# A change to a kernel

A Trainium2 kernel in raw Bass. Each change is traced through the code before it is run; then its result is given, and at the end why.

## The inputs

From the reference program:

~~~python
kernel_name = 'mk_prb_d1_jaxref_r4_5c1961'
~~~

The reference program's inputs, by name, type and shape:

~~~text
L0_attn_hidden_states: float32 [4, 1024, 256]
L0_attn_attn_norm_w: float32 [256]
L0_attn_Wq: float32 [256, 128]
L0_attn_Wk: float32 [256, 128]
L0_attn_Wv: float32 [256, 256]
L0_attn_Wg: float32 [256, 256]
L0_attn_Wgk1: float32 [256, 16]
L0_attn_Wgk2: float32 [16, 128]
L0_attn_bgk2: float32 [128]
L0_attn_gnorm_w: float32 [64]
L0_attn_Wo: float32 [256, 256]
L0_attn_mlp_norm_w: float32 [256]
L0_attn_W_gate: float32 [256, 704]
L0_attn_W_up: float32 [256, 704]
L0_attn_W_down: float32 [704, 256]
L0_ffn_norm_scale: float32 [256]
L0_ffn_w_router: float32 [8, 256]
L0_ffn_w_up: float32 [8, 1408, 256]
L0_ffn_w_down: float32 [8, 256, 704]
~~~

## The kernel

This version passes the check below. Parts that the changes do not touch are left out, as marked.

~~~python
from contextlib import ExitStack
import concourse.bass as bass
from concourse import mybir
ALU = mybir.AluOpType
ACT = mybir.ActivationFunctionType
AX = mybir.AxisListType.X
RMAX = bass.bass_isa.ReduceOp.max
F32 = mybir.dt.float32
F32R = mybir.dt.float32r
F16 = mybir.dt.float16
I32 = mybir.dt.int32
P = 128
U = 4
# ... lines 14 to 16 left out
class Tile:
    def __init__(self, h, q):
        self.h, self.q = h, q
        self.i = h * U + q
    def back(self, k):
        d = (self.q - k) // U
        return Tile(self.h + d if d else self.h, (self.q - k) % U)
def wait(eng, sem, value):
    if isinstance(value, int) and value <= 0:
        return
    eng.wait_ge(sem, value)
def rep(ap, axis, n):
    a = ap.unsqueeze(axis)
    shape = list(a.shape)
    shape[axis] = n
    return a.to_broadcast(shape)
def program(nc, x, wqk, wvg, wgk1t, wgk2, bgk2, gnw, anw, mnw, fnw, wr, wo, wup, wdn, out):
    NTOK, D = x.shape
    NT = NTOK // P
    KD = D // P
    E = wr.shape[2]
# ... lines 38 to 43 left out
    R = E + 1
# ... lines 45 to 48 left out
    MT = (NTOK * TOPK + E * (P - 1)) // P
    TT = NT + MT
# ... lines 51 to 57 left out
    meta = nc.dram_tensor("meta", (NSLOT, 2), I32, kind="Internal").ap()
    with ExitStack() as ctx:
# ... lines 60 to 62 left out
        def sem(name):
            if name not in made:
                made[name] = ctx.enter_context(nc.semaphore(name))
            return made[name]
# ... lines 67 to 74 left out
        scores = sb("scores", [P, NT, E])
        ids = sb("ids", [P, TT], I32)
        tab = sb("tab", [P, TT, 3])
        etab = sb("etab", [P, TT], I32)
# ... lines 79 to 84 left out
        ids2 = sb("ids2", [P, TT], I32)
# ... lines 86 to 114 left out
        def over(name, shape, dt=F32):
# ... lines 116 to 136 left out
        xin = over("xin", [P, U, D])
# ... lines 138 to 187 left out
        oh1 = over("oh1", [P, NT, E])
        oh2 = over("oh2", [P, NT, E])
        ohs = over("ohs", [P, NT, E])
        sc2 = over("sc2", [P, NT, E])
        ex = over("ex", [P, NT, E])
        m1 = over("m1", [P, NT])
        m2 = over("m2", [P, NT])
# ... lines 195 to 197 left out
        em2 = over("em2", [P, NT])
# ... lines 199 to 211 left out
        NCST = 14 + 4 + NH + 7
        def part(r, first, n, p=P):
            return wall[0:p, bass.ds(r, 1), first:first + n].rearrange("p o n -> p (o n)")
        def up_ap(e, lo, k):
# ... lines 216 to 224 stand in the diff
            for q in range(U):
                step(E - 1, q, (E - 1) * U + q, E, False)
            for i in range(NT, NT + 2 * U):
                step(i // U, i % U, i)
            last = (TT - 1) // U
            with eng.Fori(E + 2, last) as h:
                for q in range(U):
                    step(h, q, (E + 2) * U + q)
            for i in range(last * U, TT + tail):
                step(i // U, i % U, i)
        block = ctx.enter_context(nc.Block())
        wsem = sem("weights_loaded")
        def phase1_done(eng):
            eng.wait_ge(sem("wo_done"), NT)
            eng.wait_ge(sem("n_ready"), NT)
            eng.wait_ge(sem("og1_ready"), NT)
            eng.wait_ge(sem("base_ready"), NT)
            for s in range(2):
                eng.wait_ge(sem(f"row_out{s}"), 16 * NT // 2)
                eng.wait_ge(sem(f"n_out{s}"), 16 * NT // 2)
# ... lines 245 to 250 stand in the diff
                (w1r[:, :, CR:CO], wr.rearrange("k p n -> p k n")),
                (w1r[:, :, CO:NC1], wo.rearrange("k p n -> p k n")),
                (gk1_sb[:], wgk1t), (gk2_sb[:], wgk2), (bgk[:], bgk2),
                (anw_sb[:], anw), (fnw_sb[:], fnw), (mnw_sb[:], mnw),
                (gnw_sb[0:dv, :], gnw), (gnw_sb[dv:2 * dv, :], gnw),
            ):
                sp.dma_start(dst, src).then_inc(wsem, 16)
            sp.dma_start(stage_u[:], wup[0].rearrange("k p n -> p k n")).then_inc(sem("stage_u_in"), 16)
            sp.dma_start(stage_d[:, 0:KH - 1, :], wdn[0, 0:(KH - 1) * P, :].rearrange("(c p) n -> p c n", p=P)).then_inc(sem("stage_d_in"), 16)
# ... lines 260 to 269 stand in the diff
                if i + 2 < NT:
                    load(t.back(-2))
                if 0 <= i - 1 < NT:
                    sp.wait_ge(sem("xr_ready"), l.i + 1)
                    sp.dma_start(rows[bass.ds(l.i * P, P), :], xr[:, l.q % 2, :]).then_inc(sem(f"row_out{l.q % 2}"), 16)
                d = l.back(4)
                if 0 <= i - 5 < NT:
                    sp.wait_ge(sem("n_ready"), d.i + 1)
                    sp.dma_start(rows[bass.ds(d.i * P + ROW2, P), :], n_sb[:, d.q % 2, :]).then_inc(sem(f"n_out{d.q % 2}"), 16)
                    sp.wait_ge(sem("base_ready"), d.i + 1)
                    sp.dma_start(out[bass.ds(d.i * P, P), :], b_sb[:, d.q % 2, :]).then_inc(sem(f"base_out{d.q % 2}"), 16)
            def dense(t, free=True):
                if free:
                    sp.wait_ge(sem("xt_done"), t.i - U + 1)
                sp.dma_start(xg[:, t.q, :], rows[bass.ds(t.i * P + ROW2, P), :]).then_inc(sem(f"x_den{t.q}"), 16)
            def weights_up(e):
                sp.wait_ge(sem("up_lo"), 2 * e)
                sp.dma_start(stage_u[:], wup[bass.ds(e, 1), :, :, :].rearrange("o k p n -> p (o k) n")).then_inc(sem("stage_u_in"), 16)
            def weights_dn(e):
# ... lines 289 to 296 stand in the diff
                for q in range(U):
                    body(h, q, 2 * U + q)
            weights_up(1)
            weights_dn(1)
            sp.wait_ge(sem("n_out0"), 16 * U // 2)
            sp.wait_ge(sem("n_out1"), 16 * U // 2)
            for q in range(U):
                dense(Tile(0, q), False)
            for i in range(NT - U, NT + 5):
                body(i // U, i % U, i)
            sp.wait_ge(sem("n_out0"), 16 * NT // 2)
            sp.wait_ge(sem("n_out1"), 16 * NT // 2)
            def group(h):
                dense(Tile(h + 1, 0))
                dense(Tile(h + 1, 1))
                weights_up(h + 2)
                dense(Tile(h + 1, 2))
                weights_dn(h + 2)
                dense(Tile(h + 1, 3))
            group(0)
            with sp.Fori(1, E - 1) as h:
                group(h)
            for q in range(U):
                sp.wait_ge(sem(f"meta_out{q}"), 16 * NT * TOPK // U)
            sp.dma_start(meta_sb[:], meta.rearrange("(j p) c -> p j c", p=P)).then_inc(sem("meta_in"), 16)
        @block.gpsimd
        def _(pool):
            g = nc.gpsimd
            g.memset(ident[:], 0.0).then_inc(sem("cst"), 1)
            g.memset(ones[:], 1.0).then_inc(sem("cst"), 1)
            g.memset(smask[:], 1.0).then_inc(sem("cst"), 1)
            g.memset(hmask[:], 0.0).then_inc(sem("cst"), 1)
            g.memset(keep[:], 1.0).then_inc(sem("cst"), 1)
            g.memset(ken[:], 0.0).then_inc(sem("cst"), 1)
            g.memset(tst[:], 0.0).then_inc(sem("cst"), 1)
            g.memset(fac[:], 0.0).then_inc(sem("cst"), 1)
            g.memset(zm[:], 1.0).then_inc(sem("cst"), 1)
            g.memset(half[:], -0.5).then_inc(sem("cst"), 1)
# ... lines 335 to 339 left out
            pool.wait_ge(sem("cst"), 10)
            g.dma_start(meta.rearrange("(j p) c -> p j c", p=P), padm[:]).then_inc(sem("added"), 16)
            g.memset(stage_d[HT:P, KH - 1, :], 0.0).then_inc(sem("cst"), 1)
            pool.wait_ge(sem("cst"), 11)
            g.affine_select(out=ident[:], in_=ident[:], compare_op=ALU.not_equal, fill=1.0, base=0,
                            pattern=[[-1, P]], channel_multiplier=1).then_inc(sem("cst"), 1)
            g.affine_select(out=tri[:], in_=ones[:], compare_op=ALU.is_gt, fill=0.0, base=0,
                            pattern=[[1, P]], channel_multiplier=-1).then_inc(sem("cst"), 1)
            g.affine_select(out=cmask[:], in_=ones[:], compare_op=ALU.is_ge, fill=0.0, base=0,
                            pattern=[[1, P]], channel_multiplier=-1).then_inc(sem("cst"), 1)
            pool.wait_ge(sem("cst"), 14)
            g.memset(cmask[0:CH, CH:P], 0.0).then_inc(sem("cst"), 1)
            pool.wait_ge(sem("cst"), 15)
            g.memset(smask[:, 0:P:CH], 0.0).then_inc(sem("cst"), 1)
            g.memset(keep[:, 0:NT + 1:BT], 0.0).then_inc(sem("cst"), 1)
            g.memset(zm[:, :, 0:1], 0.0).then_inc(sem("cst"), 1)
            for h in range(NH):
                pool.wait_ge(sem("cst"), 18 + h)
                g.memset(hmask[h * dk:(h + 1) * dk, h:h + 1], 1.0).then_inc(sem("cst"), 1)
            pool.wait_ge(sem("cst"), 18 + NH)
            g.iota(iota_e[:], pattern=[[1, E]], base=0, channel_multiplier=0, allow_small_or_imprecise_dtypes=True).then_inc(sem("cst"), 1)
            g.iota(iota_e8[:], pattern=[[1, E]], base=E, channel_multiplier=0, allow_small_or_imprecise_dtypes=True).then_inc(sem("cst"), 1)
            g.iota(iota_r[:], pattern=[[1, E]], base=1, channel_multiplier=0, allow_small_or_imprecise_dtypes=True).then_inc(sem("cst"), 1)
            g.iota(iota_j[:], pattern=[[P, MT]], base=0, channel_multiplier=0, allow_small_or_imprecise_dtypes=True).then_inc(sem("cst"), 1)
            g.iota(ids2[:, 0:NT], pattern=[[P, NT]], base=0, channel_multiplier=1).then_inc(sem("cst"), 1)
            g.memset(etab[:, 0:NT], 0).then_inc(sem("cst"), 1)
            g.iota(pairs[:, :, :, 0], pattern=[[P, NT], [0, TOPK]], base=0, channel_multiplier=1).then_inc(sem("cst"), 1)
            def allreduce(col):
                g.partition_all_reduce(am[:, col:col + 1], pr[:, col:col + 1], P, RMAX).then_inc(sem("am_up" if col == 0 else "am_dn"), 1)
            def body(h, q, i):
                t = Tile(h, q)
                S = i < NT
                l = t.back(1)
                a, c, d = l.back(1), l.back(3), l.back(4)
                if 0 <= i - 4 < NT:
                    pool.wait_ge(sem("rh_ready"), c.i + 1)
                    wait(pool, sem("og1_ready"), c.i)
                    g.tensor_tensor(rhp[:], rh[:], half[:], ALU.pow).then_inc(sem("rhp_ready"), 1)
                if 0 <= i - 5 < NT:
                    pool.wait_ge(sem("s2e_ready"), d.i + 1)
                    wait(pool, sem("n_ready"), d.i - 1)
                    g.tensor_tensor(r2[:, d.q % 2:d.q % 2 + 1], s2e[:, d.q % 2:d.q % 2 + 1], half[:, 0:1], ALU.pow).then_inc(sem("r2_ready"), 1)
                if 0 <= i - 4 < NT:
                    pool.wait_ge(sem("og1_ready"), c.i + 1)
                    wait(pool, sem("t2_done"), c.i - 1)
                    g.tensor_tensor(og[:, c.q % 2, :], og1[:], gs[:, c.q % 2, :], ALU.mult).then_inc(sem("og_ready"), 1)
                if 0 <= i - 5 < NT:
                    pool.wait_ge(sem("x2_ready"), d.i + 1)
                    wait(pool, sem(f"base_out{(d.q + 1) % 2}"), 8 * (d.i - 1 - (d.q + 1) % 2) + 16)
                    g.tensor_tensor(b_sb[:, d.q % 2, :], x2[:, d.q % 2, :], xs[:, d.q, :], ALU.add).then_inc(sem("base_ready"), 1)
                if S:
                    pool.wait_ge(sem("ve_ready"), 2 * t.i + 2)
                    wait(pool, sem("xr_ready"), t.i - 1)
                    g.tensor_tensor(sd[:, q % 2, :], ve[:], half[:, 0:2], ALU.pow).then_inc(sem("sd_ready"), 1)
                if 0 <= i - 1 < NT:
                    pool.wait_ge(sem("xn_ready"), l.i + 1)
                    wait(pool, sem("base_ready"), l.i - U + 1)
                    g.tensor_tensor(xs[:, l.q, :], xin[:, l.q, :], xn[:, l.q, :], ALU.add).then_inc(sem("xs_ready"), 1)
                if 0 <= i - 2 < NT:
                    pool.wait_ge(sem("qe_ready"), a.i + 1)
                    wait(pool, sem("a_done"), a.i - 1)
# ... lines 401 to 407 stand in the diff
                    allreduce(1)
# ... lines 409 to 420 stand in the diff
                def scales():
                    g.tensor_copy(tabslot[:, x_.q, :], tab[:, bass.ds(x_.i, 1), :].rearrange("p o c -> p (o c)")).then_inc(sem("tab_ready"), 1)
# ... lines 423 to 428 stand in the diff
                    g.tensor_copy(idslot[:, w.q, 1:2], ids2[:, bass.ds(w.i, 1)]).then_inc(sem("sid_ready"), 1)
                if i == NT:
                    scales()
                    pool.wait_ge(sem("ids_full"), 2)
                if NT <= i < TT:
                    wait(pool, sem("xt_done"), t.i - 3)
# ... lines 435 to 440 stand in the diff
                        wait(pool, sem(f"meta_out{q}"), (h - 1) * 16 * TOPK)
                    for k in range(TOPK):
                        g.tensor_copy(ptok[:, r, k, :], pairs[:, bass.ds(m_.i, 1), k, :].rearrange("p o c -> p (o c)")).then_inc(sem("pt_ready"), 1)
                        g.tensor_copy(pslot[:, r, k:k + 1], slot_i[:, bass.ds(m_.i, 1), k]).then_inc(sem("pt_ready"), 1)
                if places:
                    pool.wait_ge(sem("pt_ready"), (t.i - U + 1 + (i - NT + U + 1) * (len(places) == 2)) * 2 * TOPK)
                if add:
# ... lines 448 to 454 stand in the diff
                                         in_offset=bass.IndirectOffsetOnAxis(ap=idslot[:, q, 0:1], axis=0)).then_inc(sem(f"x_gat{q}"), 16)
                if add:
                    g.indirect_dma_start(out=out, out_offset=bass.IndirectOffsetOnAxis(ap=idslot[:, w.q, 1:2], axis=0),
                                         in_=yo[:, w.q, :], in_offset=None, bounds_check=NTOK - 1, oob_is_err=False,
                                         compute_op=ALU.add).then_inc(sem("added"), 16)
                for m_, r in places:
                    for k in range(TOPK):
                        g.indirect_dma_start(out=meta, out_offset=bass.IndirectOffsetOnAxis(ap=pslot[:, r, k:k + 1], axis=0),
                                             in_=ptok[:, r, k, :], in_offset=None).then_inc(sem(f"meta_out{q}"), 16)
                if e is not None and q in (1, 2):
                    n = q - 1
                    pool.wait_ge(sem("pr_up" if n == 0 else "pr_dn"), e + 1)
# ... lines 467 to 473 stand in the diff
            s = nc.scalar
            act.preload_act_table_set("natural_log_exp_and_others")
            for k in range(KD):
                act.wait_ge(sem("w1_scaled"), k + 1)
# ... lines 478 to 484 left out
            def body(h, q, i):
                t = Tile(h, q)
# ... lines 487 to 495 left out
                if 0 <= i - 5 < NT:
                    act.wait_ge(sem("x2_ready"), d.i + 1)
                    s.activation(sq2[:], x2[:, dp, :], ACT.Square, accum_out=s2[:, dp:dp + 1]).then_inc(sem("s2_ready"), 1)
                if A:
# ... lines 500 to 502 left out
                    s.activation(e1[:], au[:], ACT.Exp, scale=-1.0).then_inc(sem("e1_ready"), 1)
# ... lines 504 to 519 left out
                if A:
                    wait(act, sem("lg_ready"), a.i)
                    s.activation(eg[:], bank[2][:, DV:2 * DV], ACT.Exp, scale=-1.0).then_inc(sem("eg_ready"), 1)
# ... lines 523 to 525 left out
                if A:
                    act.wait_ge(sem("bs_ready"), a.i + 1)
                    wait(act, sem("st_steps"), 5 * (a.i - 1))
                    s.activation(eb[:, ap, :], bs[:], ACT.Exp, scale=GSCALE).then_inc(sem("eb_ready"), 1)
                    wait(act, sem("ke_ready"), a.i)
                    s.activation(enb[:], bs[:], ACT.Exp, scale=-GSCALE).then_inc(sem("enb_ready"), 1)
# ... lines 532 to 537 left out
                    wait(act, sem(f"n_out{1 - dp}"), 8 * (d.i - 1 - (1 - dp)) + 16)
                    s.activation(n_sb[:, dp, :], x2[:, dp, :], ACT.Copy, scale=r2[:, dp:dp + 1]).then_inc(sem("n_ready"), 1)
                if A:
                    act.wait_ge(sem("lg_ready"), a.i + 1)
                    wait(act, sem("gs_ready"), a.i)
# ... lines 543 to 562 stand in the diff
                if 0 <= i - 2 < TT:
                    act.wait_ge(sem("ht_done"), d.i + 1)
                    wait(act, sem("dn_done"), d.i)
                    s.activation(hT_h[:, 0:4, :].rearrange("p c n -> p (c n)"), bank[5][:], ACT.Copy).then_inc(sem("hth_ready"), 1)
                    s.activation(hT_h[:, 4, :], bank[6][:, 0:P], ACT.Copy).then_inc(sem("hth_ready"), 1)
                    s.activation(hT_h[0:HT, 5, :], bank[6][0:HT, P:2 * P], ACT.Copy).then_inc(sem("hth_ready"), 1)
                if 0 <= i - 3 < TT:
                    act.wait_ge(sem("dn_done"), y.i + 1)
                    wait(act, sem("added"), 16 * (y.i - 2))
                    s.activation(yo[:, y.q, :], bank[7][:, 0:D], ACT.Copy, scale=tabslot[:, y.q, 2:3]).then_inc(sem("y_ready"), 1)
                if i < TT:
                    act.wait_ge(sem("xt_done"), t.i + 1)
                    wait(act, sem("up_done"), 3 * (t.i - 1))
                    s.activation(xT_h[:, q % 2].rearrange("p k n -> p (k n)"), bank[0][:, 0:D], ACT.Copy, scale=XS).then_inc(sem("xth_ready"), 1)
                if 0 <= i - 1 < TT:
                    act.wait_ge(sem("tab_ready"), u.i + 1)
                    for n, (o, w) in enumerate(SL):
                        act.wait_ge(sem("up_done"), 3 * u.i + n + 1)
# ... lines 581 to 593 stand in the diff
            v = nc.vector
            dve.wait_ge(wsem, 16 * 12)
            dve.wait_ge(sem("gk_done"), 2)
            for k in range(KD):
# ... lines 598 to 606 left out
            for k in range(KD):
                dve.wait_ge(sem("w1_hi"), k + 1)
                v.tensor_tensor(w1l[:, k, :], w1r[:, k, :], w1h[:, k, :].bitcast(F32), ALU.subtract).then_inc(sem("w1_lo"), 1)
            dve.wait_ge(sem("cst"), NCST)
            def amax_up(e, n):
                dve.wait_ge(sem("stage_u_in"), (e + 1) * 16)
                v.tensor_reduce(pm[:], stage_u[:], AX, ALU.max, apply_absolute_value=True).then_inc(sem("pm_steps"), 1)
                dve.wait_ge(sem("pm_steps"), 2 * e + 1)
                v.tensor_tensor(pmn[:], pm[:], nabs[:, n, :], ALU.mult).then_inc(sem("pm_steps"), 1)
                dve.wait_ge(sem("pm_steps"), 2 * e + 2)
                v.tensor_reduce(pr[:, 0:1], pmn[:], AX, ALU.max).then_inc(sem("pr_up"), 1)
# ... lines 618 to 620 left out
            def scale_up(e, nw):
# ... lines 622 to 626 left out
                v.tensor_scalar(ext[:, 0, bass.ds(e, 1)], amg[:, 0:1], 1.0 / (WS * XS), None, ALU.mult).then_inc(n, 1)
                dve.wait_ge(n, 3 * e + 3)
                v.tensor_scalar(fu[:], nw[:], ia[:, 0:1], WS, ALU.mult, ALU.mult).then_inc(sem("fu_ready"), 1)
                v.tensor_scalar(ext[:, 1, bass.ds(e, 1)], ia[:, 0:1], 0.5 / (WS * XS), None, ALU.mult).then_inc(sem("kap_ready"), 1)
            def scale_dn(e):
# ... lines 632 to 639 left out
                v.tensor_scalar(ext[:, 2, bass.ds(e, 1)], am2[:], amg[:, 1:2], 2.0 / WS, ALU.mult, ALU.mult).then_inc(n, 1)
            def lo_up(e, k):
                dve.wait_ge(sem("up_hi"), 2 * e + k + 1)
                v.scalar_tensor_tensor(up_ap(e, 1, k), stage_u[:, k, :], fu[:, k:k + 1], up_ap(e, 0, k), ALU.mult, ALU.subtract).then_inc(sem("up_lo"), 1)
            def lo_dn(e):
                dve.wait_ge(sem("dn_hi"), e + 1)
                v.scalar_tensor_tensor(dn_ap(e, 1), stage_d[:].rearrange("p c n -> p (c n)"), fd[:], dn_ap(e, 0), ALU.mult, ALU.subtract).then_inc(sem("dn_lo"), 1)
            def body(h, q, i):
                t = Tile(h, q)
# ... lines 649 to 653 left out
                if C:
                    dve.wait_ge(sem("sq_ready"), c.i + 1)
                    v.tensor_reduce(ss[:], sq[:].rearrange("p (h e) -> p h e", h=NH), AX, ALU.add).then_inc(sem("ss_ready"), 1)
                    dve.wait_ge(sem("ss_ready"), c.i + 1)
                    wait(dve, sem("rhp_ready"), c.i)
                    v.tensor_scalar(rh[:], ss[:], 1.0 / dv, 1e-6, ALU.mult, ALU.add).then_inc(sem("rh_ready"), 1)
                if 0 <= i - 1 < NT:
# ... lines 661 to 663 left out
                    v.tensor_scalar(xr[:, lp, :], xin[:, l.q, :], mv[:, lp, 0:1], sd[:, lp, 1:2], ALU.subtract, ALU.mult).then_inc(sem("xr_ready"), 1)
                if 0 <= i - 5 < NT:
# ... lines 666 to 668 left out
                    v.tensor_tensor(x2[:, dp, :], bank[7][:, 0:D], xn[:, d.q, :], ALU.add).then_inc(sem("x2_ready"), 1)
                if 0 <= i - 1 < NT:
                    wait(dve, sem("x2_ready"), l.i - U + 1)
                    wait(dve, sem("xs_ready"), l.i - U + 1)
                    v.tensor_scalar(xn[:, l.q, :], xin[:, l.q, :], mv[:, lp, 0:1], sd[:, lp, 0:1], ALU.subtract, ALU.mult).then_inc(sem("xn_ready"), 1)
                if B:
                    dve.wait_ge(sem("sig_ready"), b.i + 1)
                    wait(dve, sem("og_ready"), b.i - 1)
                    v.tensor_tensor(gs[:, bp, :], bank[2][:, DV:2 * DV], sig[:], ALU.mult).then_inc(sem("gs_ready"), 1)
                if C:
                    dve.wait_ge(sem("rhp_ready"), c.i + 1)
                    wait(dve, sem("og_ready"), c.i)
                    v.tensor_tensor(og1[:].rearrange("p (h e) -> p h e", h=NH), bank[5][:, 0:DV].rearrange("p (h e) -> p h e", h=NH),
                                    rep(rhp[:], 2, dv), ALU.mult).then_inc(sem("og1_ready"), 1)
                if 0 <= i - 5 < NT:
                    dve.wait_ge(sem("s2_ready"), d.i + 1)
                    wait(dve, sem("r2_ready"), d.i - 1)
                    v.tensor_scalar(s2e[:, dp:dp + 1], s2[:, dp:dp + 1], 1.0 / D, 1e-6, ALU.mult, ALU.add).then_inc(sem("s2e_ready"), 1)
                if S:
                    k = sem("ln_steps")
                    dve.wait_ge(sem(f"x_in{q}"), 16 * h + 16)
                    v.bn_stats(st[:], xin[:, q, :]).then_inc(k, 1)
                    dve.wait_ge(k, 2 * t.i + 1)
                if B:
# ... lines 693 to 695 left out
                    v.scalar_tensor_tensor(sbd[:, 0], rep(tst[:], 1, NH), fac[:], rep(hmask[:], 2, dv), ALU.mult, ALU.mult).then_inc(n, 1)
                if S:
                    v.bn_aggr(mv[:, q % 2, :], st[:]).then_inc(k, 1)
                if B:
                    dve.wait_ge(sem("a_done"), b.i + 1)
                    wait(dve, sem("o_done"), b.i)
                    v.tensor_tensor(at[:], bank[3][:].rearrange("p (h n) -> p h n", h=NH), rep(cmask[:], 1, NH), ALU.mult).then_inc(sem("at_ready"), 1)
                    dve.wait_ge(sem("m_done"), b.i + 1)
                    dve.wait_ge(n, 5 * b.i + 1)
                    v.scalar_tensor_tensor(tst[:], tst[:], fac[:], bank[4][:, 0:dv], ALU.mult, ALU.add).then_inc(n, 1)
                if B:
                    dve.wait_ge(n, 5 * b.i + 2)
                    v.scalar_tensor_tensor(sbd[:, 1], rep(tst[:], 1, NH), eb[:, bp, CH - 1:CH], rep(hmask[:], 2, dv), ALU.mult, ALU.mult).then_inc(n, 1)
                if S:
                    dve.wait_ge(k, 2 * t.i + 2)
                    wait(dve, sem("sd_ready"), t.i)
                    v.tensor_scalar(ve[:, 0:1], mv[:, q % 2, 1:2], 1e-5, None, ALU.add).then_inc(sem("ve_ready"), 1)
                    v.tensor_scalar(ve[:, 1:2], mv[:, q % 2, 1:2], 1.0 + 1e-6, 1e-11, ALU.mult, ALU.add).then_inc(sem("ve_ready"), 1)
                if A:
                    dve.wait_ge(sem("qk_done"), a.i + 1)
                    dve.wait_ge(sem("au_ready"), a.i + 1)
                    v.tensor_scalar(mu[:], bank[1][:, 0:P], bgk[:], 0.0, ALU.add, ALU.min).then_inc(sem("mu_ready"), 1)
                    v.tensor_copy(scores[:, bass.ds(a.i, 1), :].rearrange("p o e -> p (o e)"), bank[1][:, 3 * P:3 * P + E]).then_inc(sem("sc_ready"), 1)
                if B:
                    dve.wait_ge(n, 5 * b.i + 3)
                    v.scalar_tensor_tensor(tst[:], tst[:], eb[:, bp, CH - 1:CH], bank[4][:, dv:2 * dv], ALU.mult, ALU.add).then_inc(n, 1)
                    v.tensor_tensor(fac[:], eb[:, bp, P - 1:P], keep[:, bass.ds(b.i + 1, 1)], ALU.mult).then_inc(n, 1)
                if A:
                    dve.wait_ge(sem("le_ready"), a.i + 1)
                    dve.wait_ge(sem("mu_ready"), a.i + 1)
                    v.tensor_tensor(gl[:], mu[:], le[:], ALU.subtract).then_inc(sem("gl_ready"), 1)
                    dve.wait_ge(sem("gl_ready"), a.i + 1)
                    wait(dve, sem("enb_ready"), a.i)
                    v.tensor_tensor_scan(bs[:], smask[:], gl[:], 0.0, ALU.mult, ALU.add).then_inc(sem("bs_ready"), 1)
                if C:
                    dve.wait_ge(sem("oh_ready"), c.i + 1)
                    v.tensor_tensor(ol_[:].rearrange("p k n -> p (k n)"), bank[6][:, 0:D],
                                    oh_[:].rearrange("p k n -> p (k n)").bitcast(F32), ALU.subtract).then_inc(sem("ol_ready"), 1)
                if 0 <= i - 1 < NT:
                    dve.wait_ge(sem("xh_ready"), l.i + 1)
                    v.tensor_tensor(xl[:, lp].rearrange("p k n -> p (k n)"), bank[0][:, 0:D],
                                    xh[:, lp].rearrange("p k n -> p (k n)").bitcast(F32), ALU.subtract).then_inc(sem("xl_ready"), 1)
                if A:
                    dve.wait_ge(sem("eb_ready"), a.i + 1)
                    wait(dve, sem("qbd_ready"), a.i - 1)
                    wait(dve, sem("o_done"), a.i - 1)
                    v.scalar_tensor_tensor(qe[:, ap, :], bank[1][:, P:2 * P], QSCALE, eb[:, ap, :], ALU.mult, ALU.mult).then_inc(sem("qe_ready"), 1)
                    dve.wait_ge(sem("enb_ready"), a.i + 1)
                    wait(dve, sem("kt_done"), a.i - 1)
# ... lines 745 to 760 stand in the diff
                    body(h, q, 2 * U + q)
            dve.wait_ge(sem("kap_ready"), 1)
            dve.wait_ge(sem("sd_steps"), 4)
            for n in range(3):
                v.tensor_scalar(tab[:, 0:NT, n], ones[:, 0:NT], ext[:, n, 0:1], None, ALU.mult).then_inc(sem("tab_dense"), 1)
            rs = [0]
            def link(ins):
                rs[0] += 1
                ins.then_inc(sem("rt_steps"), 1)
                dve.wait_ge(sem("rt_steps"), rs[0])
            def pick(src, m, oh):
                link(v.tensor_reduce(m[:], src[:], AX, ALU.max))
                link(v.tensor_tensor(eqm[:], src[:], rep(m[:], 2, E), ALU.is_equal))
                link(v.scalar_tensor_tensor(key[:], eqm[:], float(-E), rep(iota_e8[:], 1, NT), ALU.mult, ALU.add))
                link(v.tensor_reduce(ix[:], key[:], AX, ALU.min))
                link(v.tensor_tensor(oh[:], rep(ix[:], 2, E), rep(iota_e[:], 1, NT), ALU.is_equal))
            def places():
                link(v.tensor_copy(tot[:], bank[4][:, 256:512].rearrange("p (t e) -> p e t", e=E)))
                link(v.tensor_tensor_scan(inc[:].rearrange("p e t -> p (e t)"), zm[:].rearrange("p e t -> p (e t)"),
                                          tot[:].rearrange("p e t -> p (e t)"), 0.0, ALU.mult, ALU.add))
                link(v.tensor_scalar(pad[:], inc[:, :, NT - 1], float(P - 1), None, ALU.add))
                link(v.tensor_copy(rem[:], pad[:]))
                link(v.tensor_scalar(rem[:], rem[:], 7, 7, ALU.logical_shift_right, ALU.logical_shift_left))
                link(v.tensor_copy(pad[:], rem[:]))
                link(v.tensor_tensor_scan(end[:], ones[:, 0:E], pad[:], 0.0, ALU.mult, ALU.add))
                link(v.tensor_tensor(start[:], end[:], pad[:], ALU.subtract))
                link(v.tensor_tensor(inc[:], inc[:], tot[:], ALU.subtract))
                link(v.tensor_tensor(inc[:], inc[:], rep(start[:], 2, NT), ALU.add))
            def slots():
                link(v.tensor_tensor(key[:], bank[4][:, 0:256].rearrange("p (t e) -> p t e", e=E), inc[:].rearrange("p e t -> p t e"), ALU.add))
                for k, o in enumerate((oh1, oh2)):
                    link(v.tensor_tensor(eqm[:], key[:], o[:], ALU.mult))
                    link(v.tensor_reduce(slf[:, :, k], eqm[:], AX, ALU.add))
                v.tensor_copy(slot_i[:], slf[:]).then_inc(sem("slots_ready"), 1)
            def probabilities():
                dve.wait_ge(sem("ex_ready"), 2)
                link(v.tensor_reduce(den[:], ex[:], AX, ALU.add))
                link(v.reciprocal(rden[:], den[:]))
                v.tensor_copy(pairs[:, :, 0, 1].bitcast(F32), rden[:]).then_inc(sem("pair_ready"), 1)
                dve.wait_ge(sem("pair_ready"), 1)
                v.tensor_tensor(pairs[:, :, 1, 1].bitcast(F32), em2[:], rden[:], ALU.mult).then_inc(sem("slots_ready"), 1)
            def regions():
                link(v.tensor_tensor(cmp[:], rep(iota_j[:], 2, E), rep(end[:], 1, MT), ALU.is_ge))
                link(v.tensor_reduce(rj[:], cmp[:], AX, ALU.add))
# ... lines 805 to 823 stand in the diff
                if 0 <= i - 2 < TT:
                    for n, (c0, c1, rr_, b_) in enumerate(((0, 4, P, 5), (4, 5, P, 6), (5, 6, HT, 6))):
                        dve.wait_ge(sem("hth_ready"), 3 * d.i + 3)
                        f = 0 if b_ == 5 else (c0 - 4) * P
                        v.tensor_tensor(hT_l[0:rr_, c0:c1, :].rearrange("p c n -> p (c n)"), bank[b_][0:rr_, f:f + (c1 - c0) * P],
                                        hT_h[0:rr_, c0:c1, :].rearrange("p c n -> p (c n)"), ALU.subtract).then_inc(sem("htl_ready"), 1)
                if i < TT:
# ... lines 831 to 837 stand in the diff
                        scale_up(e, fnw_sb)
                    if q == 1:
                        scale_dn(e)
                        lo_up(e, 0)
                    if q == 2:
                        lo_dn(e)
                if 0 <= i - 1 < TT:
# ... lines 845 to 849 left out
                if e is not None:
                    if q == 0:
                        amax_dn(e)
                    if q == 1:
# ... lines 854 to 865 stand in the diff
                    dve.wait_ge(sem("etab_ready"), 2)
                    dve.wait_ge(sem("meta_in"), 16)
                    v.tensor_copy(ids[:, NT:TT], meta_sb[:, :, 0]).then_inc(sem("ids_full"), 1)
                    v.tensor_copy(ids2[:, NT:TT], meta_sb[:, :, 0]).then_inc(sem("ids_full"), 1)
                    dve.wait_ge(sem("up_lo"), 2 * R)
# ... lines 871 to 873 left out
                    for n in range(3):
                        link(v.tensor_tensor(prod, oneh[:], rep(ext[:, n, 1:R], 1, MT), ALU.mult))
                        if n < 2:
                            v.tensor_reduce(tab[:, NT:TT, n], prod, AX, ALU.add).then_inc(sem("tab_full"), 1)
                            dve.wait_ge(sem("tab_full"), n + 1)
# ... lines 879 to 884 stand in the diff
            m = nc.tensor
            def three(outp, hi, lo, whi, wlo, first, last):
                m.matmul(outp, hi, whi, start=first, stop=False, skip_group_check=True)
                m.matmul(outp, hi, wlo, start=False, stop=False, skip_group_check=True)
# ... lines 889 to 892 left out
            pe.wait_ge(sem("cst"), NCST)
            pe.wait_ge(sem("w1_lo"), KD)
            def body(h, q, i):
                t = Tile(h, q)
# ... lines 897 to 900 left out
                if B:
                    pe.wait_ge(sem("ke_ready"), b.i + 1)
                    wait(pe, sem("st_steps"), 5 * b.i)
                    m.transpose(bank[4][:, P:2 * P], ke[:, bp, :], ident[:]).then_inc(sem("kt_done"), 1)
                if A:
                    pe.wait_ge(sem("xl_ready"), a.i + 1)
                    wait(pe, sem("ke_ready"), a.i)
                    wait(pe, sem("sc_ready"), a.i)
# ... lines 909 to 915 left out
                if B:
                    pe.wait_ge(sem("qbd_ready"), b.i + 1)
                    wait(pe, sem("at_ready"), b.i)
# ... lines 919 to 926 left out
                if 0 <= i - 1 < NT:
                    pe.wait_ge(sem("xr_ready"), l.i + 1)
                    wait(pe, sem("xl_ready"), l.i)
# ... lines 930 to 932 left out
                if A:
                    wait(pe, sem("v_ready"), a.i)
                    wait(pe, sem("gs_ready"), a.i)
# ... lines 936 to 938 left out
                if C:
                    pe.wait_ge(sem("og_ready"), c.i + 1)
                    wait(pe, sem("ol_ready"), c.i)
# ... lines 942 to 944 left out
                if B:
                    pe.wait_ge(sem("st_steps"), 5 * b.i + 3)
                    pe.wait_ge(sem("at_ready"), b.i + 1)
                    wait(pe, sem("og1_ready"), b.i)
# ... lines 949 to 955 left out
                if C:
                    pe.wait_ge(sem("ol_ready"), c.i + 1)
                    wait(pe, sem("x2_ready"), c.i)
                    for k in range(KD):
                        ins = three(bank[7][:, 0:D], oh_[:, k, :], ol_[:, k, :], w1h[:, k, CO:NC1], w1l[:, k, CO:NC1], k == 0, k == KD - 1)
                    ins.then_inc(sem("wo_done"), 1)
            for i in range(2 * U):
                body(i // U, i % U, i)
# ... lines 964 to 976 stand in the diff
                if i == NT + 1:
# ... lines 978 to 983 stand in the diff
                    rd = pe.value_load(etab[0:1, bass.ds(d.i, 1)], min_val=0, max_val=R - 1)
                if 0 <= i - 2 < TT:
                    pe.wait_ge(sem("h_ready"), 3 * d.i + 3)
                    wait(pe, sem("htl_ready"), 3 * d.i)
                    for c in range(KH):
                        w = P if c < KH - 1 else HT
                        ins = m.transpose(bank[5 + c // 4][0:w, (c % 4) * P:(c % 4 + 1) * P], hid[:, c * P:c * P + w], ident[:])
                    ins.then_inc(sem("ht_done"), 1)
                if i == 1:
# ... lines 993 to 1000 stand in the diff
                    for k in range(KD):
                        ins = m.transpose(bank[0][:, k * P:(k + 1) * P], xg[:, q, k * P:(k + 1) * P], ident[:])
                    ins.then_inc(sem("xt_done"), 1)
                if 0 <= i - 1 < TT:
                    pe.wait_ge(sem("xtl_ready"), u.i + 1)
                    for n, (o, w) in enumerate(SL):
                        wait(pe, sem("h_ready"), 3 * (u.i - 1) + n + 1)
                        for k in range(KD):
                            xhi, xlo = xT_h[:, u.q % 2, k, :], xT_l[:, u.q % 2, k, :]
                            ins = three(bank[1 + n][:, 0:2 * w], xhi, xlo, part(ru, UPH + k * NUP + 2 * o, 2 * w), part(ru, UPL + k * NUP + 2 * o, 2 * w),
# ... lines 1011 to 1016 stand in the diff
                        w = P if c < KH - 1 else HT
# ... lines 1018 to 1023 stand in the diff
    import concourse.bacc as _bacc
    from concourse.bass_utils import run_bass_kernel_spmd as _run
    a = {k[3:]: np.asarray(v) for k, v in inputs.items()}
    x = a["attn_hidden_states"]
    B, T, D = x.shape
# ... lines 1029 to 1033 left out
    up = [banks(a["attn_W_gate"], a["attn_W_up"])] + [banks(w[H:].T, w[:H].T) for w in a["ffn_w_up"]]
# ... lines 1035 to 1056 left out
~~~

## The check

Each version is built for the chip and then run in the instruction-level simulator with its race detector on. The run must end, and the outputs must be finite and agree with the reference within bounds. A version can fail by a data race, a semaphore race, a deadlock, NaN or inf, wrong values, a read of memory that it has not written, or a refusal by the build. The simulator fills memory that was never written with NaN and refuses most reads of bytes that still belong to an earlier tile.

## Change 1, to the kernel above

~~~diff
--- before.py
+++ after.py
@@ -216,9 +216,11 @@
             return part(e, (UPH, UPL)[lo] + k * NUP, NUP)
         def dn_ap(e, lo):
             return part(e, (DNH, DNL)[lo], KH * D)
-        def run2(eng, step, tail=3):
-            for i in range(2 * U):
-                step(i // U, i % U, i, i // U + 1)
+        def dense(step, i):
+            step(i // U, i % U, i, i // U + 1)
+        def run2(eng, step, first=3, tail=3):
+            for i in range(first, 2 * U):
+                dense(step, i)
             with eng.Fori(2, E - 1) as h:
                 for q in range(U):
                     step(h, q, 2 * U + q, h + 1)
@@ -245,6 +247,12 @@
                 eng.wait_ge(sem(f"base_out{s}"), 16 * NT // 2)
         @block.sync
         def _(sp):
+            def load(t):
+                wait(sp, sem("xs_ready"), t.i - U + 1)
+                wait(sp, sem("xr_ready"), t.i - U + 1)
+                sp.dma_start(xin[:, t.q, :], x[bass.ds(t.i * P, P), :]).then_inc(sem(f"x_in{t.q}"), 16)
+            load(Tile(0, 0))
+            load(Tile(0, 1))
             for dst, src in (
                 (w1r[:, :, CQ:CV], wqk.rearrange("k p n -> p k n")),
                 (w1r[:, :, CV:CR], wvg.rearrange("k p n -> p k n")),
@@ -260,10 +268,6 @@
             sp.dma_start(stage_d[0:HT, KH - 1, :], wdn[0, (KH - 1) * P:HID, :]).then_inc(sem("stage_d_in"), 16)
             sp.wait_ge(sem("fill_ready"), 1)
             sp.dma_start(rows[NTOK:NTOK + P, :], zrow[:]).then_inc(sem("fill_out"), 16)
-            def load(t):
-                wait(sp, sem("xs_ready"), t.i - U + 1)
-                wait(sp, sem("xr_ready"), t.i - U + 1)
-                sp.dma_start(xin[:, t.q, :], x[bass.ds(t.i * P, P), :]).then_inc(sem(f"x_in{t.q}"), 16)
             def body(h, q, i):
                 t = Tile(h, q)
                 l = t.back(1)
@@ -289,8 +293,6 @@
                 sp.wait_ge(sem("dn_lo"), e)
                 sp.dma_start(stage_d[:, 0:KH - 1, :], wdn[bass.ds(e, 1), 0:(KH - 1) * P, :].rearrange("o (c p) n -> p (o c) n", p=P)).then_inc(sem("stage_d_in"), 16)
                 sp.dma_start(stage_d[0:HT, KH - 1, :], wdn[bass.ds(e, 1), (KH - 1) * P:HID, :].rearrange("o p n -> (o p) n")).then_inc(sem("stage_d_in"), 16)
-            load(Tile(0, 0))
-            load(Tile(0, 1))
             for i in range(2 * U):
                 body(i // U, i % U, i)
             with sp.Fori(2, NT // U - 1) as h:
@@ -401,7 +403,7 @@
                     g.tensor_tensor(qbd[:, a.q % 2, :, :], rep(qe[:, a.q % 2, :], 1, NH), rep(hmask[:], 2, P), ALU.mult).then_inc(sem("qbd_ready"), 1)
             for i in range(2 * U):
                 body(i // U, i % U, i)
-                if i == 1:
+                if i == 2:
                     pool.wait_ge(sem("pr_up"), 1)
                     allreduce(0)
                     pool.wait_ge(sem("pr_dn"), 1)
@@ -409,12 +411,6 @@
             with pool.Fori(2, NT // U) as h:
                 for q in range(U):
                     body(h, q, 2 * U + q)
-            for i in range(NT, NT + 5):
-                body(i // U, i % U, i)
-            phase1_done(pool)
-            pool.wait_ge(sem("fill_out"), 16)
-            pool.wait_ge(sem("added"), 16)
-            pool.wait_ge(sem("tab_dense"), 3)
             def step(h, q, i, e=None, more=True):
                 t = Tile(h, q)
                 x_, w = t.back(2), t.back(6)
@@ -423,6 +419,9 @@
                 if i == NT + 2:
                     pool.wait_ge(sem("tab_full"), 3)
                 add = 0 <= i - 6 < TT
+                if i == 6:
+                    phase1_done(pool)
+                    pool.wait_ge(sem("fill_out"), 16)
                 if add:
                     pool.wait_ge(sem("y_ready"), w.i + 1)
                     wait(pool, sem("added"), w.i * 16 + 16)
@@ -435,6 +434,8 @@
                     g.tensor_copy(idslot[:, q, 0:1], ids[:, bass.ds(t.i, 1)]).then_inc(sem("id_ready"), 1)
                 places = [(t.back(U), q)] * (U <= i < NT) + [(t, U + q)] * (NT - U <= i < NT)
                 if i == U:
+                    scales()
+                    pool.wait_ge(sem("added"), 16)
                     pool.wait_ge(sem("slots_ready"), 2)
                 for m_, r in places:
                     if r == q:
@@ -448,7 +449,7 @@
                     pool.wait_ge(sem("sid_ready"), w.i + 1)
                 if NT <= i < TT:
                     pool.wait_ge(sem("id_ready"), t.i - NT + 1)
-                if 0 <= i - 2 < TT and i != NT:
+                if 0 <= i - 2 < TT and i not in (U, NT):
                     scales()
                 if NT <= i < TT:
                     g.indirect_dma_start(out=xg[:, q, :], out_offset=None, in_=rows,
@@ -467,7 +468,13 @@
                     wait(pool, sem("pr_copied"), 2 * (e - 1) + n)
                     g.tensor_tensor(prc[:, n:n + 1], pr[:, n:n + 1], ones[:, 0:1], ALU.mult).then_inc(sem("pr_copied"), 1)
                     allreduce(n)
-            run2(pool, step, 6)
+            for i in range(NT, NT + 5):
+                body(i // U, i % U, i)
+                if i == NT + 2:
+                    pool.wait_ge(sem("tab_dense"), 3)
+                    for k in range(3):
+                        dense(step, k)
+            run2(pool, step, tail=6)
             pool.wait_ge(sem("added"), 16 * TT + 16)
         @block.scalar
         def _(act):
@@ -543,20 +550,14 @@
                     s.activation(sig[:], gs1[:], ACT.Exp, scale=-1.0).then_inc(sem("sig_ready"), 1)
             for i in range(2 * U):
                 body(i // U, i % U, i)
-                if i == 1:
+                if i == 3:
                     hi_up(0, 0)
                     hi_up(0, 1)
-                if i == 2:
+                if i == 4:
                     hi_dn(0)
             with act.Fori(2, NT // U) as h:
                 for q in range(U):
                     body(h, q, 2 * U + q)
-            for i in range(NT, NT + 5):
-                body(i // U, i % U, i)
-            act.wait_ge(sem("rt_ex"), 1)
-            s.activation(ex[:].rearrange("p t e -> p (t e)"), sc2[:].rearrange("p t e -> p (t e)"), ACT.Exp).then_inc(sem("ex_ready"), 1)
-            act.wait_ge(sem("rt_em2"), 1)
-            s.activation(em2[:], m2[:], ACT.Exp).then_inc(sem("ex_ready"), 1)
             def step(h, q, i, e=None, more=True):
                 t = Tile(h, q)
                 u, d, y = t.back(1), t.back(2), t.back(3)
@@ -581,13 +582,25 @@
                         wait(act, sem("h_ready"), 3 * (u.i - 1) + n + 1)
                         s.activation(sg[:, o:o + w], bank[1 + n][:, 0:w], ACT.Silu, scale=tabslot[:, u.q, 0:1]).then_inc(sem("sg_ready"), 1)
                 if e is not None:
-                    if i == 0:
+                    if i == U:
                         phase1_done(act)
                     if q == 0:
                         hi_up(e, 0)
                         hi_up(e, 1)
                     if q == 1:
                         hi_dn(e)
+            for i in range(NT, NT + 5):
+                body(i // U, i % U, i)
+                if i == NT + 2:
+                    dense(step, 0)
+                    act.wait_ge(sem("rt_ex"), 1)
+                    s.activation(ex[:].rearrange("p t e -> p (t e)"), sc2[:].rearrange("p t e -> p (t e)"), ACT.Exp).then_inc(sem("ex_ready"), 1)
+                    act.wait_ge(sem("rt_em2"), 1)
+                    s.activation(em2[:], m2[:], ACT.Exp).then_inc(sem("ex_ready"), 1)
+                if i == NT + 3:
+                    dense(step, 1)
+                if i == NT + 4:
+                    dense(step, 2)
             run2(act, step)
         @block.vector
         def _(dve):
@@ -745,16 +758,18 @@
                     v.tensor_tensor(ke[:, ap, :], bank[1][:, 2 * P:3 * P], enb[:], ALU.mult).then_inc(sem("ke_ready"), 1)
             for i in range(2 * U):
                 body(i // U, i % U, i)
-                if i == 0:
+                if i == 1:
                     amax_up(0, 0)
+                if i == 2:
                     amax_dn(0)
-                if i == 1:
+                if i == 3:
                     scale_up(0, mnw_sb)
                     scale_dn(0)
-                if i == 2:
+                if i == 4:
                     lo_up(0, 0)
+                if i == 5:
                     lo_up(0, 1)
-                if i == 3:
+                if i == 6:
                     lo_dn(0)
             with dve.Fori(2, NT // U) as h:
                 for q in range(U):
@@ -805,19 +820,6 @@
                 link(v.tensor_scalar(rj[:], rj[:], float(E - 1), 1.0, ALU.min, ALU.add))
                 v.tensor_copy(etab[:, NT:TT], rj[:]).then_inc(sem("etab_ready"), 1)
                 v.tensor_tensor(oneh[:], rep(rj[:], 2, E), rep(iota_r[:], 1, MT), ALU.is_equal).then_inc(sem("etab_ready"), 1)
-            for i in range(NT, NT + 5):
-                body(i // U, i % U, i)
-                if i == NT + 1:
-                    dve.wait_ge(sem("sc_ready"), NT)
-                    pick(scores, m1, oh1)
-                if i == NT + 2:
-                    link(v.scalar_tensor_tensor(sc2[:], oh1[:], -3.0e38, scores[:], ALU.mult, ALU.add))
-                    pick(sc2, m2, oh2)
-                if i == NT + 3:
-                    link(v.tensor_tensor(ohs[:], oh1[:], oh2[:], ALU.add))
-                    v.tensor_tensor(sc2[:], scores[:], rep(m1[:], 2, E), ALU.subtract).then_inc(sem("rt_ex"), 1)
-                    v.tensor_tensor(m2[:], m2[:], m1[:], ALU.subtract).then_inc(sem("rt_em2"), 1)
-                    amax_up(1, 1)
             def step(h, q, i, e=None, more=True):
                 t = Tile(h, q)
                 u, d, y = t.back(1), t.back(2), t.back(3)
@@ -831,7 +833,7 @@
                     dve.wait_ge(sem("xth_ready"), t.i + 1)
                     v.scalar_tensor_tensor(xT_l[:, q % 2].rearrange("p k n -> p (k n)"), bank[0][:, 0:D], XS,
                                            xT_h[:, q % 2].rearrange("p k n -> p (k n)"), ALU.mult, ALU.subtract).then_inc(sem("xtl_ready"), 1)
-                if i == 1:
+                if i == U + 1:
                     phase1_done(dve)
                 if e is not None:
                     if q == 0:
@@ -854,12 +856,12 @@
                         lo_up(e, 1)
                     if q == 3 and more:
                         amax_up(e + 1, 1)
-                if i == 0:
+                if i == 1:
                     dve.wait_ge(sem("px_done"), 1)
                     places()
-                if i == 1:
+                if i == 2:
                     slots()
-                if i == 2:
+                if i == 3:
                     probabilities()
                     regions()
                 if i == NT - 1:
@@ -879,6 +881,23 @@
                         else:
                             link(v.tensor_reduce(ysc[:], prod, AX, ALU.add))
                             v.tensor_tensor(tab[:, NT:TT, 2], ysc[:], meta_sb[:, :, 1].bitcast(F32), ALU.mult).then_inc(sem("tab_full"), 1)
+            for i in range(NT, NT + 5):
+                body(i // U, i % U, i)
+                if i == NT + 1:
+                    amax_up(1, 1)
+                    dve.wait_ge(sem("sc_ready"), NT)
+                    pick(scores, m1, oh1)
+                if i == NT + 2:
+                    link(v.scalar_tensor_tensor(sc2[:], oh1[:], -3.0e38, scores[:], ALU.mult, ALU.add))
+                    pick(sc2, m2, oh2)
+                    link(v.tensor_tensor(ohs[:], oh1[:], oh2[:], ALU.add))
+                    v.tensor_tensor(sc2[:], scores[:], rep(m1[:], 2, E), ALU.subtract).then_inc(sem("rt_ex"), 1)
+                    v.tensor_tensor(m2[:], m2[:], m1[:], ALU.subtract).then_inc(sem("rt_em2"), 1)
+                    dense(step, 0)
+                if i == NT + 3:
+                    dense(step, 1)
+                if i == NT + 4:
+                    dense(step, 2)
             run2(dve, step)
         @block.tensor
         def _(pe):
@@ -964,13 +983,6 @@
             with pe.Fori(2, NT // U) as h:
                 for q in range(U):
                     body(h, q, 2 * U + q)
-            for i in range(NT, NT + 5):
-                body(i // U, i % U, i)
-            pe.wait_ge(sem("ke_ready"), NT)
-            pe.wait_ge(sem("gs_ready"), NT)
-            pe.wait_ge(sem("og1_ready"), NT)
-            pe.wait_ge(sem("up_lo"), 2)
-            pe.wait_ge(sem("dn_lo"), 1)
             def step(h, q, i, e=None, more=True):
                 t = Tile(h, q)
                 u, d = t.back(1), t.back(2)
@@ -978,6 +990,17 @@
                     pe.wait_ge(sem("up_lo"), 2 * R)
                     pe.wait_ge(sem("dn_lo"), R)
                     pe.wait_ge(sem("etab_ready"), 1)
+                if i == 0:
+                    pe.wait_ge(sem("xl_ready"), NT)
+                if i == 1:
+                    pe.wait_ge(sem("ke_ready"), NT)
+                    pe.wait_ge(sem("gs_ready"), NT)
+                    pe.wait_ge(sem("at_ready"), NT)
+                    pe.wait_ge(sem("up_lo"), 2)
+                if i == 2:
+                    pe.wait_ge(sem("og1_ready"), NT)
+                    pe.wait_ge(sem("ol_ready"), NT)
+                    pe.wait_ge(sem("dn_lo"), 1)
                 if 0 <= i - 1 < TT:
                     ru = pe.value_load(etab[0:1, bass.ds(u.i, 1)], min_val=0, max_val=R - 1)
                 if 0 <= i - 2 < TT:
@@ -993,8 +1016,6 @@
                     pe.wait_ge(sem("rt_ex"), 1)
                     m.matmul(bank[4][:, 0:256], tri[:], ohs[:].rearrange("p t e -> p (t e)"), start=True, stop=True)
                     m.matmul(bank[4][:, 256:512], ones[:], ohs[:].rearrange("p t e -> p (t e)"), start=True, stop=True).then_inc(sem("px_done"), 1)
-                if i == 2:
-                    pe.wait_ge(sem("x2_ready"), NT)
                 if i < TT:
                     pe.wait_ge(sem(f"x_den{q}" if i < NT else f"x_gat{q}"), 16 * (h if i < NT else h - E) + 16)
                     wait(pe, sem("xtl_ready"), t.i)
@@ -1011,6 +1032,8 @@
                                         k == 0, k == KD - 1)
                         ins.then_inc(sem("up_done"), 1)
                 if 0 <= i - 2 < TT:
+                    if i == 2:
+                        pe.wait_ge(sem("x2_ready"), NT)
                     pe.wait_ge(sem("htl_ready"), 3 * d.i + 3)
                     wait(pe, sem("y_ready"), d.i)
                     for c in range(KH):
@@ -1018,6 +1041,10 @@
                         ins = three(bank[7][:, 0:D], hT_h[0:w, c, :], hT_l[0:w, c, :], part(rd, DNH + c * D, D, w), part(rd, DNL + c * D, D, w),
                                     c == 0, c == KH - 1)
                     ins.then_inc(sem("dn_done"), 1)
+            for i in range(NT, NT + 5):
+                body(i // U, i % U, i)
+                if i >= NT + 2:
+                    dense(step, i - NT - 2)
             run2(pe, step)
 def kernel(**inputs):
     import numpy as np
~~~

### Trace

1. The hunks, in order.
 - `dense(step, i)` is split out and `run2` starts at `first=3`.
 - SP: `load` and the two first loads of `xin` move ahead of the weight DMAs.
 - Pool: the expert 0 all-reduces move from i==1 to i==2. The phase 1 tail moves below `step`, and steps 0..2 run after body NT+2. `phase1_done` and `fill_out` move to i==6, and `added` to i==U beside an early `scales()`.
 - ACT: `hi_up(0)` moves to 3 and `hi_dn(0)` to 4. `phase1_done` moves from i==0 to i==U. Steps 0, 1, 2 follow bodies NT+2, NT+3, NT+4, and the two `Exp` follow step 0.
 - DVE: expert 0 scaling is spread over i=1..6. `phase1_done` moves from 1 to U+1. `places`, `slots` and `probabilities` each move one step later, and routing finishes at NT+2.
 - PE: steps 0..2 are interleaved, with bank waits at steps 0, 1 and 2 and `x2_ready` before the down product.

2. Names and counts. `run2(pool, step, tail=6)` binds the keyword, and steps 0..2 plus `range(3, 8)` cover 0..7 once. SP's own `dense(t, free)` is local to its function, so `run2` still finds the outer one. The semaphore totals keep their values.

3. Early `xin` loads. Tiles 0 and 1 wait for xs_ready >= -3 and -2, which `wait` skips. The old code also issued them without waiting for the weights. Only their queue place changes, and DVE still waits for x_in at 16.

4. Expert 0, deadlock check. DVE increments pr_up after body 1 and pr_dn after body 2; Pool waits for both after body 2. DVE `scale_up(0)` is after body 3, past Pool's reduces. ACT `hi_up(0)` after body 3 needs fu_ready from DVE after body 3, while DVE `lo_up(0,0)` comes after body 4. `lo_dn(0)` after body 6 needs `hi_dn(0)` from ACT after body 4. Each edge points to an earlier or equal stage, with no cycle.

5. PSUM bank 0 at PE step 0, after body NT+2. Phase 1 last transposes into it at i=NT. DVE's last read increments xl_ready to NT; the new wait is `sem("xl_ready"), NT`. That DVE read itself waited for xh_ready, so ACT's conversion is done too. Closed.

6. Banks 1, 2, 3 at PE step 1, after body NT+3. A ends at i=NT+1 and B at NT+2. ke_ready NT covers bank 1: `mu`, `scores` and `qe` precede it on DVE. gs_ready NT covers the gate half of bank 2. The last printed bank 3 reader is `at`, covered by the new at_ready NT. The instruction that raises `v_ready` is in left-out lines.

7. Bank 4. The px matmuls write at step 1. DVE's last read for tile NT-1 is the `tst` update that takes `bank[4][:, dv:2 * dv]`. Would rt_ex be raised before that read ends? rt_ex now comes after body NT+2 and a long chain of `link` waits on the same FIFO engine, so the read is behind it. `ohs` is linked before rt_ex, so its data are ready.

8. Banks 5, 6, 7 at PE step 2, after body NT+4. og1_ready NT and ol_ready NT stand before the `hid` transposes. x2_ready NT now stands immediately before the first bank 7 matmul; the x transposes and up products between use banks 0 to 3. DVE raises x2_ready to NT in body NT+4, ahead of its step 2. No cycle.

9. Cross-engine progress in the tail. DVE `amax_up(1,1)` at NT+1 sets pr_up=2; its stage load was issued by SP before the tail behind up_lo>=2. Pool step 1 takes pr_up>=2 and reduces. DVE step 0 `scale_up(1)` needs that am_up, then `amax_dn(1)` raises pr_dn to 2, which Pool step 2 needs before Pool body NT+3. DVE step 0 also needs xth_ready 1, from ACT step 0, from PE step 0. All of those follow only bodies NT+2, so none needs Pool body NT+3. ACT step 0 `hi_up(1,*)` needs fu_ready from DVE step 0, then rt_ex, already issued.

10. Next round: PE body NT+3 needs og_ready NT from Pool body NT+3, which needs DVE body NT+3, which follows DVE step 0. PE step 1 then gives px_done for DVE `places`. ACT step 1 needs tab_ready 1, written by Pool step 2. ACT `hi_dn(1)` needs `scale_dn(1)`, which needs Pool step 2. It advances.

11. Pool at i==U. DVE now raises the second slots_ready at step 3, while DVE and ACT step 3 need tab_ready 3, which is tile 2's `scales` at Pool step 4. The new `scales()` precedes the slots_ready wait, and `i not in (U, NT)` prevents a second copy. Without that order there would be a cycle; with it there is none.

12. DRAM order on Pool. The pad DMA of `meta` is waited for by added>=16 at i==U, before the first scatter and before any add, so only the pad can meet it. Adds into `out` start at i==6 behind `phase1_done`, which includes base_out. Gathers start at NT, after fill_out at 6.

13. Overlay. ACT `hi_up(1)` and DVE `lo_up(1)` now write row 1 of `wall` while phase 1 tiles live; the guard covers only rows from 2 on. Do `over` tiles lie in row 1? Lines 114 to 136 decide and are left out. Already, routing tiles (`oh1`, `oh2`, `ex`) outlived the old `hi_up(1)`, so those avoid the bytes it writes; for `xin`, `xn`, `x2` nothing printed decides. The guards at U and U+1 fit a layout starting at row 2.

14. Routing tiles against row 2. ACT `hi_up(2)` at step 4 needs fu_ready of expert 2, which DVE issues after step 3's `probabilities`, which holds the last reads of `ex` and `em2`, and `regions`. `oh1` ended at step 2. Closed.

15. Late guard for the row-2 writes: `phase1_done` waits for wo_done, n_ready, og1_ready, base_ready and the output DMAs, all produced by tail bodies, which precede `run2` on every engine that runs it. SP reaches them without needing step 3, so no hang.

16. Weighing: the printed waits order every moved PSUM use, and the wait graph has no cycle. The riskiest new access is the row 1 write during the tail; no printed line shows a conflict, and routing tiles are known to be clear of its `hi_up` bytes. The riskiest printed one is the step 1 up product, closed by ke_ready, gs_ready and at_ready at NT. The forecast is a pass, with a data race on the overlay as the remaining danger.

Verdict before the run: it passes the check (chance of passing: 72 in 100).

### Result

The version passed the check.

## Why change 1 passed

A near version failed with a data race:

~~~text
RaceCondition: Single-core race (core 0)
WRITE(meta) without proper synchronization with prior op WRITE(meta) that updates added to 16, but this WRITE only waited on added >= 0. Both are SDMA packets (numbered per (queue, engine) ring, over the whole run, in the order their producers registered them): prior is packets on SWDGE queue 0 (qPoolDynamic) engines 0,1,2,3,4,5,6,7,8,9,10,11,12,13,14,15 (#0 on engine 0); current is packet #1 on SWDGE queue 0 (qPoolDynamic) engine 0: same ring (engine 0), but no packet from #0 up to (not including) #1 carries DMB or WB, and a bit on the later packet itself orders nothing before it. Remedy: DMB [cut]
[cut]
~~~

From that version to this one:

~~~diff
--- before.py
+++ after.py
@@ -423,5 +423,4 @@
                     phase1_done(pool)
                     pool.wait_ge(sem("fill_out"), 16)
-                    pool.wait_ge(sem("added"), 16)
                 if add:
                     pool.wait_ge(sem("y_ready"), w.i + 1)
@@ -437,4 +436,5 @@
                 if i == U:
                     scales()
+                    pool.wait_ge(sem("added"), 16)
                     pool.wait_ge(sem("slots_ready"), 2)
                 for m_, r in places:
~~~

The `meta` buffer was easiest to break. Pool first fills it with `g.dma_start(meta.rearrange("(j p) c -> p j c", p=P), padm[:])`, which raises `added` by 16. The first scatters into `meta` come from `places`, which is non-empty from `U <= i < NT`, so at step 4. The old kernel waited for `added` before any step. Here `pool.wait_ge(sem("added"), 16)` stands under `if i == U:`, ahead of those scatters. Adds into `out`, which also raise `added`, begin only at step 6, so only the pad can meet that wait.

The near version had the wait under `if i == 6`, after the scatters of steps 4 and 5. Its message names the pair: a WRITE(meta) whose prior WRITE(meta) updates `added` to 16, while the current one "only waited on added >= 0". Both sit on the same SWDGE ring, which the message says orders nothing here. The Trainium skill's DMA page states the deciding rule: two DMAs through one engine or queue are not ordered, and the completion semaphore is the only ordering. Without the wait, a pad write could land over a scattered pair.

The moved PSUM uses are held by PE waits such as `xl_ready` and `at_ready` at `NT`. The simulator pass does not settle the chip.

The trace in hindsight. Step 12 decided the case: it placed the wait at i==U, before the first scatter and before any add. Step 11 correctly traced why the early `scales()` is needed.

Step 3 is false in "Only their queue place changes": in the old order both loads followed `sp.wait_ge(sem("fill_ready"), 1)`, and now they precede it.

Step 16 went further than the print shows in "the printed waits order every moved PSUM use": the reader behind `v_ready` is not printed, as step 6 itself said.

Step 13 rested on left-out overlay lines. The pass settles that doubt as far as the simulator's race detector sees: the row 1 writes before `phase1_done` raised no fault. Step 16 ranked that doubt as the main risk and did not name the `meta` wait.

To carry over. When a wait on a DMA's completion moves from before a stepped loop into one of its steps, find the first step that writes the same DRAM buffer and check that the wait stands before it, even when both DMAs use one queue. Check too that no other increment of that semaphore can meet it.
